# A change to a kernel

A Trainium2 kernel in raw Bass. Each change is traced through the code before it is run; then its result is given, and at the end why.

## The kernel

This version passes the check below. Parts that the changes do not touch are left out, as marked.

~~~python
from contextlib import ExitStack
import concourse.bass as bass
from concourse import mybir
F32 = mybir.dt.float32
F32R = mybir.dt.float32r
BF16 = mybir.dt.bfloat16
# ... lines 7 to 12 stand in the diff
P = 128
KIB = 1024
class Chain:
    def __init__(self, eng, sem):
        self.eng, self.sem, self.n = eng, sem, 0
# ... lines 18 to 21 left out
def gps_layer(nc, x, src, dst, W1, b1, gamma, beta, W2, b2, WqT, bq, WkT, bk, WvT, bv, WoT, bo,
              rwT, w1T, fb1, w2T, fb2, out):
    T, D = x.shape
    NB = -(-T // P)
    TP = NB * P
    LAST = T - (NB - 1) * P
    KC = D // P
    H = 8
    DH = D // H
    NPAIR = H // 2
    TILES = [(c, min(512, TP - c)) for c in range(0, TP, 512)]
    KTILES = [(c, min(512, T - c)) for c in range(0, T, 512)]
    NT = len(TILES)
    E = src.shape[0]
    EP = max(p for p in range(1, P + 1) if E % p == 0)
    EC = E // EP
# ... lines 38 to 46 stand in the diff
    FC = F // P
    CAP = 512
    NG = H * NB
    EPS_K, EPS_LN = 1e-6, 1e-5
    q_dram = nc.dram_tensor("q_scratch", [2, D, TP], F32, kind="Internal").ap()
# ... lines 52 to 58 stand in the diff
        def sem(name):
            return ctx.enter_context(nc.semaphore(name))
        ident = sb("ident", [P, P], F32)
        ones_m = sb("ones_m", [P, P], F32)
        head_ones = sb("head_ones", [P, P], F32)
        before = sb("before", [P, P], F32)
        iota_f = sb("iota_f", [P, P], F32)
        later = sb("later", [P, P], F32)
        key_pc = sb("key_pc", [P, EC], F32)
        key_off = sb("key_off", [P, EC], F32)
# ... lines 69 to 75 stand in the diff
        nt_a = sb("nt_a", [P, NB], F32)
        nt_i = sb("nt_i", [P, NB], I32)
        rowsum = sb("rowsum", [P, NG], F32)
        negr = sb("negr", [P, NG], F32)
        negmax = sb("negmax", [P, 2], F32)
        dinv = sb("dinv", [P, NB], F32)
        deg = sb("deg", [P, NB], F32)
        var_c = sb("var_c", [P, NB], F32)
        vecs = sb("vecs", [P, 4 * KC + FC], F32)
        bq_sb, bk_sb, gamma_sb, beta_sb = (vecs[:, r * KC:(r + 1) * KC] for r in range(4))
        fb1_sb = vecs[:, 4 * KC:4 * KC + FC]
        nbias = sb("nbias", [P, NB], F32)
        small = sb("small", [P, 2 * KC], F32)
        top8 = sb("top8", [P, NB, 8], F32)
        idx8 = sb("idx8", [P, NB, 8], U32)
        arena_base = -(-nc.sbuf_base // 64) * 64
        def at(name, kib, shape, dt):
            return nc.alloc_sbuf_tensor_at(name, shape, dt, offset=arena_base + int(kib * KIB))
        H1 = at("H1", 177, [P, NB, D], F32)
        VV = at("VV", 0, [P, H, NB, P], F32R)
        XT = [at("xt_hi", 40, [P, KC, TP], F32R), at("xt_lo", 60, [P, KC, TP], F32R)]
        WH = [[at(f"w{r}_{'hl'[k]}", 80 + 16 * r + 8 * k, [P, KC, D], F32R) for k in range(2)] for r in range(2)]
        WRAW = [at(f"wraw{r}", 112 + 8 * r, [P, KC, D], F32) for r in range(2)]
        X = at("X", 128, [P, NB, D], F32)
        QF = [at(f"qf{r}", 128 + 15 * r, [P, TP], F32) for r in range(2)]
        QH = [at(f"qh{r}", 133 + 15 * r, [P, TP], F32R) for r in range(2)]
        QL = [at(f"ql{r}", 138 + 15 * r, [P, TP], F32R) for r in range(2)]
        bv_all = at("bv_all", 158, [P, D], F32)
        b1_all = at("b1_all", 160, [P, D], F32)
        vt = at("vt", 162, [P, 2, D], F32)
        key_eq = at("key_eq", 166, [P, KCOLS, EP], BF16)
        krow = [at(f"krow{r}", 168 + 4 * r, [P, KCOLS * EP], F32) for r in range(2)]
        e_dst = at("e_dst", 148, [KR, KK, EP], I32)
        e_src = at("e_src", 149, [KR, KK, EP], I32)
        key_rows = at("key_rows", 150, [KR, KK, EP], F32)
        vec_rows = at("vec_rows", 151, [4 * KC + FC, P], F32)
        QS = [at(f"qs{r}", 0 + 20 * r, [P, 2, TP], F32R) for r in range(2)]
        KS = [at(f"ks{r}", 10 + 20 * r, [P, TP], F32R) for r in range(2)]
# ... lines 114 to 116 left out
        PR = [at(f"pr{r}", 90 + 5 * r, [P, TP], F32) for r in range(2)]
        OP = at("OP", 100, [P, NPAIR, TP], F32)
        OM = at("OM", 120, [P, NPAIR, TP], F32)
        ON = [at("on_hi", 40, [P, NPAIR, TP], F32R), at("on_lo", 60, [P, NPAIR, TP], F32R)]
        WO = [at("wo_hi", 0, [P, KC, D], F32R), at("wo_lo", 8, [P, KC, D], F32R)]
        WO_RAW = at("wo_raw", 140, [P, KC, D], F32)
        head_rows = at("head_rows", 155, [P, D], F32)
        sums_t = at("sums_t", 80, [H, TP], F32)
# ... lines 125 to 142 stand in the diff
        F1 = [at("f1_hi", 7, [P, KC, F], F32R), at("f1_lo", 11, [P, KC, F], F32R)]
        idxf = at("idxf", 15, [P, NB, 8], F32)
        F2_RAW = at("f2_raw", 36, [P, FC, D], F32)
        FB2 = [at("fb2_hi", 36, [1, D], F32R), at("fb2_lo", 38, [1, D], F32R)]
# ... lines 147 to 161 stand in the diff
        ps_flat = PS[:, :, :].rearrange("p a b -> p (a b)")
        const_done = sem("const_done")
        x_pad = sem("x_pad")
        x_in = [sem(f"x_in{b}") for b in range(NB)]
        bias_in = sem("bias_in")
        vec_in = sem("vec_in")
        vec_done = sem("vec_done")
        ln_ready = sem("ln_ready")
        edge_in = sem("edge_in")
        w_in = [sem(f"w_in{n}") for n in range(4)]
        w_hi = sem("w_hi")
        w_lo = sem("w_lo")
# ... lines 174 to 180 stand in the diff
        key_in = sem("key_in")
        krow_in = [sem(f"krow_in{r}") for r in range(2)]
        key_cmp = sem("key_cmp")
        idx_ready = sem("idx_ready")
        scat_done = [sem(f"scat_done{r}") for r in range(NCOPY)]
# ... lines 186 to 211 left out
        av_done = sem("av_done")
# ... lines 213 to 217 left out
        o_sum = sem("o_sum")
# ... lines 219 to 221 left out
        on_lo = sem("on_lo")
        wo_in = sem("wo_in")
        wo_hi = sem("wo_hi")
        wo_lo = sem("wo_lo")
        xr_in = sem("xr_in")
# ... lines 227 to 234 stand in the diff
        dr_ps = sem("dr_ps")
        dr_done = sem("dr_done")
        hs_hi = sem("hs_hi")
        hs_lo = sem("hs_lo")
        g_ps = sem("g_ps")
# ... lines 240 to 242 left out
        gr_lo = sem("gr_lo")
# ... lines 244 to 248 left out
        h2_hi = sem("h2_hi")
        h2_lo = sem("h2_lo")
# ... lines 251 to 254 left out
        x2t_hi = sem("x2t_hi")
        x2t_lo = sem("x2t_lo")
# ... lines 257 to 271 left out
        def blk(b):
            return slice(b * P, (b + 1) * P)
# ... lines 274 to 277 left out
        C_PARTS = [(0, 4), (4, 7), (7, NB)]
# ... lines 279 to 281 left out
        def row_bcast(v):
            return v.rearrange("(a n) -> a n", a=1).to_broadcast([P, v.shape[0]])
# ... lines 284 to 286 left out
        def _(sp):
# ... lines 288 to 303 left out
            def load_keys(n):
                if n >= 2:
                    sp.wait_ge(key_cmp, n - 1)
                rows = key_flat[n * KCOLS * EP:(n + 1) * KCOLS * EP]
                sp.dma_start(krow[n % 2][:, :], row_bcast(rows)).then_inc(krow_in[n % 2], 16)
# ... lines 309 to 314 left out
            def load_stack(h, slot, half):
                rows = bass.ds(h * DH, DH)
                part = slice(half * DH, (half + 1) * DH)
                sp.dma_start(QS[slot][part, :, :].bitcast(F32),
                             q_dram[:, rows, :].rearrange("l d t -> d l t")).then_inc(stack_in[slot], 16)
                sp.dma_start(KS[slot][part, :].bitcast(F32), k_dram[half, rows, :]).then_inc(stack_in[slot], 16)
            def load_values(h, slot):
                sp.dma_start(VS[slot][:, :, :].bitcast(F32).rearrange("p b d -> p (b d)"),
                             v_dram[:, bass.ds(h, 1), :].rearrange("p a n -> p (a n)")).then_inc(vs_in[slot], 16)
            for b in range(NB):
                sp.wait_ge(v_lo, b + 1)
                sp.dma_start(v_dram[:, :, blk(b)], VV[:, :, b, :].bitcast(F32)).then_inc(v_out, 16)
                if b >= 2:
                    load_keys(b)
            for j in range(2 * NPAIR):
                sp.wait_ge(qk_lo, NT * (j + 1))
                pr, d = j % NPAIR, (q_dram if j < NPAIR else k_dram)
                sp.dma_start(d[0, blk(pr), :], QH[j % 2][:, :].bitcast(F32)).then_inc(qk_out[j % 2], 16)
                sp.dma_start(d[1, blk(pr), :], QL[j % 2][:, :].bitcast(F32)).then_inc(qk_out[j % 2], 16)
                for n in range(KEY_V + KEY_QK[j] + 2, min(KEY_V + KEY_QK[j + 1] + 2, NKC)):
                    load_keys(n)
# ... lines 336 to 347 stand in the diff
            for b in range(NB):
                n = P if b < NB - 1 else LAST
                if b % 2 == 0:
                    sp.wait_ge(s_ready, 4 + b // 2)
                sp.dma_start(ACC[0:n, b, :], x[b * P:b * P + n, :]).then_inc(xr_in, 16)
            sp.wait_ge(s_ready, 9)
            sp.dma_start(WO_RAW[:, :, :], w_view(WoT)).then_inc(wo_in, 16)
            with sp.Fori(1, NPAIR) as p:
                for s in range(2):
                    for half in range(2):
                        sp.wait_ge(s_ready, (p - 1) * (2 * NB) + (s + 1) * NB + 2 * half)
                        load_stack(p * 2 + s, s, half)
# ... lines 360 to 372 stand in the diff
            sp.wait_ge(h2_ps, NB)
            sp.dma_start(RW_RAW[:, :, :], w_view(rwT)).then_inc(f_in, 16)
            sp.dma_start(F1_RAW[:, :, :], w_view(w1T)).then_inc(f_in, 16)
            sp.dma_start(F2_RAW[:, :, :], w_view(w2T)).then_inc(f_in, 16)
            sp.dma_start(fb2_row[:, :], fb2.rearrange("(a n) -> a n", a=1)).then_inc(f_in, 16)
# ... lines 378 to 383 left out
        def _(gp):
            link = Chain(gp, pool)
            nc.gpsimd.memset(X[:, NB - 1, :], 0.0).then_inc(x_pad, 1)
            nc.gpsimd.memset(zeros[:, :], 0.0).then_inc(zeros_set, 1)
            nc.gpsimd.memset(ones_m[:, :], 1.0)
            link(nc.gpsimd.iota(dump[:, :], pattern=[[0, 1]], base=CSIZE, channel_multiplier=1,
# ... lines 390 to 393 left out
            nc.gpsimd.memset(ident[:, :], 0.0)
            link(nc.gpsimd.memset(before[:, :], 1.0))
            nc.gpsimd.affine_select(out=ident[:, :], in_=ident[:, :], compare_op=ALU.not_equal, fill=1.0,
                                    base=0, pattern=[[-1, P]], channel_multiplier=1)
            nc.gpsimd.affine_select(out=before[:, :], in_=before[:, :], compare_op=ALU.is_gt, fill=0.0,
                                    base=0, pattern=[[1, P]], channel_multiplier=-1)
            nc.gpsimd.iota(iota_f[:, :], pattern=[[1, P]], base=0, channel_multiplier=0,
                           allow_small_or_imprecise_dtypes=True).then_inc(const_done, 1)
            gp.wait_ge(zeros_set, 1)
# ... lines 403 to 421 stand in the diff
            gp.wait_ge(ks_ps, 1)
            gp.wait_ge(qk_out[1], 32 * NPAIR)
            link(nc.gpsimd.memset(head_rows[:, :], 1.0))
            link(nc.gpsimd.affine_select(out=head_rows[:, :], in_=head_rows[:, :], compare_op=ALU.is_ge, fill=0.0,
                                         base=0, pattern=[[1, D]], channel_multiplier=-DH))
            nc.gpsimd.affine_select(out=head_rows[:, :], in_=head_rows[:, :], compare_op=ALU.is_ge, fill=0.0,
# ... lines 428 to 449 stand in the diff
        def _(act):
            def xt_high(b):
                act.wait_ge(xt_ps, b + 1)
                nc.scalar.activation(XT[0][:, :, bass.ds(b * P, P)],
                                     PS[:, bass.ds(b % 2, 1), :].rearrange("p a (c t) -> p (a c) t", c=KC),
                                     ACT.Copy).then_inc(xt_hi, 1)
            def v_high(b):
                act.wait_ge(v_biased, b + 1)
                nc.scalar.activation(VV[:, :, bass.ds(b, 1), 0:DH].rearrange("p h a d -> p (h a) d"),
                                     vt[:, bass.ds(b % 2, 1), :].rearrange("p a (h d) -> p (a h) d", h=H),
                                     ACT.Copy).then_inc(v_hi, 1)
# ... lines 461 to 464 left out
            def weight_high(n):
                for half in range(2):
                    c = slice(half * KC // 2, (half + 1) * KC // 2)
                    nc.scalar.activation(WH[n % 2][0][:, c, :], WRAW[n % 2][:, c, :], ACT.Copy).then_inc(w_hi, 1)
            act.dma_start(e_dst[:, :, :], dst.rearrange("(k r p) -> r k p", k=KK, p=EP)).then_inc(edge_in, 16)
            act.dma_start(e_src[:, :, :], src.rearrange("(k r p) -> r k p", k=KK, p=EP)).then_inc(edge_in, 16)
# ... lines 471 to 510 left out
            def exp_step(p, i):
# ... lines 512 to 515 left out
                nc.scalar.activation(PR[i % 2][:, 0:T], SN[i % 2][:, :], ACT.Exp, scale=-1.0,
                                     bias=negmax[:, i % 2:i % 2 + 1],
                                     accum_out=rowsum[:, bass.ds(g, 1)]).then_inc(p_exp, 1)
            def hi_step(p, i):
                g = p * (2 * NB) + i
                if i % 2 == 0 and not (first(p) and i < 4):
                    act.wait_ge(av_done, p * NB + i // 2 - 1)
                for part, (b0, b1) in enumerate(PARTS):
                    act.wait_ge(pt_ps, g * 2 + (part + 1))
                    nc.scalar.activation(PT[i // 2 % 2][0][:, b0:b1, (i % 2) * P:(i % 2 + 1) * P], pt_banks(b0, b1),
                                         ACT.Copy).then_inc(pt_hi, 1)
            def out_step(p, k):
                a, m = ((OP, OM) if k < NB // 2 else (OM, OP))
                cols = slice((k % (NB // 2)) * 2 * P, (k % (NB // 2) + 1) * 2 * P)
                act.wait_ge(av_done, p * NB + k + 1)
                keep, move = ((slice(0, DH), slice(DH, P)) if k < NB // 2 else (slice(DH, P), slice(0, DH)))
                nc.scalar.activation(one(OP[keep, bass.ds(p, 1), cols]), PS[keep, 6 + k % 2, 0:2 * P], ACT.Copy)
                nc.scalar.activation(one(OM[keep, bass.ds(p, 1), cols]), PS[move, 6 + k % 2, 0:2 * P],
                                     ACT.Copy).then_inc(o_out, 1)
# ... lines 535 to 565 left out
            nc.scalar.activation(WO[0][:, :, :], WO_RAW[:, :, :], ACT.Copy).then_inc(wo_hi, 1)
            act.wait_ge(rt_ps, 1)
            nc.scalar.activation(sums_t[:, :], ps_flat[0:H, 3 * 512:3 * 512 + TP], ACT.Copy).then_inc(rt_done, 1)
            act.wait_ge(av_done, NG // 2)
            for t, (c0, w) in enumerate(TILES):
# ... lines 571 to 584 stand in the diff
                        scaled(b)
            act.wait_ge(dd_ready, len(C_PARTS))
            for b in range(*C_PARTS[-1]):
                scaled(b)
            def roots_row(part):
                b0, b1 = ROOTS[part]
                act.wait_ge(rt_ps, 2 + part)
                nc.scalar.activation(roots_t[:, b0 * P:b1 * P], ps_flat[0:1, 6 * 512:6 * 512 + (b1 - b0) * P],
                                     ACT.Copy).then_inc(rt_done, 1)
            def roots_spread(t):
                c0, w = TILES[t]
                act.wait_ge(dr_ps, t + 1)
                nc.scalar.activation(dinv_all[:, c0:c0 + w], PS[:, 7 - t % 2, 0:w], ACT.Copy).then_inc(dr_done, 1)
# ... lines 598 to 602 left out
            nc.scalar.activation(W2H[0][:, :, :], W2_RAW[:, :, :], ACT.Copy).then_inc(w2_hi, 1)
            act.wait_ge(hs_lo, NB)
            for c in range(KC):
                act.wait_ge(bn_done, max(c, 1))
                scale, bias = small[:, c:c + 1], small[:, KC + c:KC + c + 1]
                nc.scalar.activation(GR[0][:, c, :], G[:, c, :], ACT.Relu, scale=scale, bias=bias)
                nc.scalar.activation(G[:, c, :], G[:, c, :], ACT.Relu, scale=scale, bias=bias).then_inc(gr_relu, 1)
            act.wait_ge(g_ps, KC * NT)
            with act.Fori(0, NB) as b:
                act.wait_ge(h2_b, b + 1)
                nc.scalar.activation(one(H2[0][:, bass.ds(b, 1), :]), one(ht[:, bass.ds(b % 2, 1), :]), ACT.Copy,
                                     scale=dinv[:, bass.ds(b, 1)]).then_inc(h2_hi, 1)
            act.wait_ge(f_in, 64)
            for raw, hi in ((RW_RAW, RW[0]), (F1_RAW, F1[0]), (F2_RAW, F2[0])):
                nc.scalar.activation(hi[:, :, :], raw[:, :, :], ACT.Copy).then_inc(f_hi, 1)
            nc.scalar.activation(ones_r[:, :], ones_m[0:1, :], ACT.Copy)
            act.wait_ge(f_lo, 3)
            nc.scalar.activation(FB2[0][:, :], fb2_row[:, :], ACT.Copy).then_inc(f_hi, 1)
            def x2t_high(b):
                act.wait_ge(x2t_ps, b + 1)
                nc.scalar.activation(X2T[0][:, :, blk(b)], PS[:, 2 + b % 2, :].rearrange("p (c t) -> p c t", c=KC),
                                     ACT.Copy).then_inc(x2t_hi, 1)
            def gelu(t, f):
                n, (c0, w) = FC * t + f, TILES[t]
                act.wait_ge(u_ps, n + 1)
                nc.scalar.activation(HF[:, f, c0:c0 + w], PS[:, (6, 7, 0)[n % 3], 0:w], ACT.Gelu,
                                     bias=fb1_sb[:, f:f + 1]).then_inc(u_gelu, 1)
                act.wait_ge(u_gelu, n + 1)
                nc.scalar.activation(HFH[0][:, f, c0:c0 + w], HF[:, f, c0:c0 + w], ACT.Copy).then_inc(u_hi, 1)
# ... lines 632 to 638 left out
            for t in (1, 2):
                for f in range(FC):
                    gelu(t, f)
            act.wait_ge(mk_done, 2)
            for b in range(NB):
                nc.scalar.activation(EL[:, b, :], LG[:, b, :], ACT.Exp, bias=l1neg[:, b:b + 1],
                                     accum_out=zsum[:, b:b + 1]).then_inc(el_done, 1)
        @block.vector
        def _(ve):
            V = nc.vector
            link = Chain(ve, dve)
            def rsqrt(out_t, in_t, n):
                t, ti = nt_a[:, 0:n], nt_i[:, 0:n]
                link(V.tensor_scalar(ti, in_t.bitcast(I32), 1, None, ALU.logical_shift_right))
                link(V.tensor_scalar(out_t.bitcast(I32), ti, float(-0x5F3759DF), -1.0, ALU.add, ALU.mult))
                for _ in range(3):
                    link(V.scalar_tensor_tensor(t, out_t, -0.5, out_t, ALU.mult, ALU.mult))
                    link(V.tensor_tensor(t, t, in_t, ALU.mult))
                    link(V.scalar_tensor_tensor(out_t, t, 1.5, out_t, ALU.add, ALU.mult))
            def ln_stats(b0, b1, src_of, arrived):
# ... lines 659 to 665 left out
                link(V.tensor_scalar(var_c[:, b0:b1], ln_mv[:, b0:b1, 1], EPS_LN, None, ALU.add))
                rsqrt(rstd[:, b0:b1], var_c[:, b0:b1], b1 - b0)
            def layernorm(b0, b1, src_of, dst_of, free, arrived, done):
                ln_stats(b0, b1, src_of, arrived)
                for b in range(b0, b1):
                    free(b)
                    V.tensor_scalar(dst_of(b), src_of(b), ln_mv[:, b, 0:1], rstd[:, b:b + 1],
                                    ALU.subtract, ALU.mult).then_inc(done, 1)
# ... lines 674 to 676 left out
            def ln_factors(b0, b1):
                ln_stats(b0, b1, lambda b: X[:, b, :], lambda b: ve.wait_ge(x_in[b], 16))
                V.scalar_tensor_tensor(nbias[:, b0:b1], ln_mv[:, b0:b1, 0], -1.0, rstd[:, b0:b1],
                                       ALU.mult, ALU.mult).then_inc(ln_ready, 1)
            ve.wait_ge(edge_in, 32)
            V.scalar_tensor_tensor(key_rows[:, :, :], e_dst[:, :, :], float(TP), e_src[:, :, :],
                                   ALU.mult, ALU.add).then_inc(key_made, 1)
            layernorm_1(0, 2)
            ve.wait_ge(const_done, 1)
            link(V.tensor_scalar(later[:, :], before[:, :], 256.0, 1.0, ALU.mult, ALU.add))
            ve.wait_ge(key_ps, 1)
            link(V.tensor_copy(key_pc[0:EP, :], PS[0:EP, 7, 0:EC]))
            V.tensor_copy(vecs[:, :], PS[:, 7, EC:EC + 4 * KC + FC]).then_inc(vec_done, 1)
            link(V.tensor_scalar(key_off[0:EP, :], key_pc[0:EP, :], dump[0:EP, :], None, ALU.subtract))
            def compare_keys(n):
                ve.wait_ge(krow_in[n % 2], 16 * (n // 2 + 1))
                for i in range(KCOLS):
                    c = n * KCOLS + i
                    last = V.scalar_tensor_tensor(key_eq[0:EP, i, :], krow[n % 2][0:EP, i * EP:(i + 1) * EP],
                                                  key_pc[0:EP, c:c + 1], later[0:EP, 0:EP], ALU.is_equal, ALU.mult,
                                                  accum_out=key_sum[0:EP, c:c + 1])
                last.then_inc(key_cmp, 1)
                ve.wait_ge(key_cmp, n + 1)
                if n + 1 in IDX_CHUNKS:
# ... lines 701 to 706 stand in the diff
                for half in range(2):
                    c = slice(half * KC // 2, (half + 1) * KC // 2)
                    ve.wait_ge(w_hi, 2 * n + half + 1)
                    last = V.tensor_tensor(WH[n % 2][1][:, c, :], WRAW[n % 2][:, c, :],
                                           WH[n % 2][0][:, c, :].bitcast(F32), ALU.subtract)
# ... lines 712 to 717 left out
            def v_bias(b):
                ve.wait_ge(v_ps, b + 1)
                V.tensor_tensor(one(vt[:, bass.ds(b % 2, 1), :]), one(PS[:, bass.ds(b % 2 + 2, 1), :]), bv_all[:, :],
                                ALU.add).then_inc(v_biased, 1)
            def h1_bias(b):
                ve.wait_ge(h1_ps, b + 1)
                V.tensor_tensor(one(H1[:, bass.ds(b, 1), :]), one(PS[:, bass.ds(b % 2 + 4, 1), :]), b1_all[:, :],
                                ALU.add).then_inc(h1_done, 1)
# ... lines 726 to 769 left out
            link(V.tensor_scalar(negr[:, :], PS[:, 6, 0:NG], EPS_K, None, ALU.add))
            link(V.reciprocal(negr[:, :], negr[:, :]))
            link(V.tensor_scalar(negr[:, :], negr[:, :], -1.0, None, ALU.mult))
            def first(p):
                return type(p) is int and p == 0
            def neg_step(p, i):
# ... lines 776 to 779 left out
                V.tensor_scalar(SN[i % 2][:, :], ps_flat[:, 0:T], negr[:, bass.ds(g, 1)], None, ALU.mult, ALU.min,
                                accum_out=negmax[:, i % 2:i % 2 + 1]).then_inc(s_neg, 1)
            def lo_step(p, i):
                g = p * (2 * NB) + i
                q = slice((i % 2) * P, (i % 2 + 1) * P)
                for part, (b0, b1) in enumerate(PARTS):
                    ve.wait_ge(pt_hi, g * 2 + (part + 1))
                    V.tensor_tensor(PT[i // 2 % 2][1][:, b0:b1, q], pt_banks(b0, b1),
                                    PT[i // 2 % 2][0][:, b0:b1, q].bitcast(F32), ALU.subtract).then_inc(pt_lo, 1)
            def pair_sum(p):
                ve.wait_ge(o_out, NB * p + NB)
                V.tensor_tensor(one(OP[:, bass.ds(p, 1), :]), one(OP[:, bass.ds(p, 1), :]), one(OM[:, bass.ds(p, 1), :]),
                                ALU.add).then_inc(o_sum, 1)
            def att_steps(p):
                for i in range(2 * NB):
# ... lines 795 to 797 left out
                    if first(p) and i >= NB:
                        if i == NB:
                            ve.wait_ge(xr_in, 16 * (NB + 1))
                        V.tensor_tensor(ACC[:, i - NB, :], ACC[:, i - NB, :], bo_all[:, :], ALU.add).then_inc(xr_b, 1)
# ... lines 802 to 806 left out
            for s in range(2):
                V.memset(PR[s][:, T:TP], 0.0).then_inc(p_pad, 1)
# ... lines 809 to 814 left out
            ve.wait_ge(p_exp, NG)
            V.reciprocal(rowsum[:, :], rowsum[:, :]).then_inc(rinv_done, 1)
            pair_sum(NPAIR - 1)
            ve.wait_ge(o_sum, NPAIR)
            def normalise(t, p):
                n, (c0, w) = NPAIR * t + p, TILES[t]
                ve.wait_ge(r_ps, n + 1)
                V.tensor_tensor(OP[:, p, c0:c0 + w], PS[:, n % 3, 0:w], OP[:, p, c0:c0 + w], ALU.mult).then_inc(on_f, 1)
# ... lines 823 to 828 left out
            for n, (t, p) in enumerate(steps):
                normalise(t, p)
                if n == 1:
                    ve.wait_ge(wo_hi, 1)
                    V.tensor_tensor(WO[1][:, :, :], WO_RAW[:, :, :], WO[0][:, :, :].bitcast(F32),
                                    ALU.subtract).then_inc(wo_lo, 1)
# ... lines 835 to 837 left out
            def acc_add(b):
                ve.wait_ge(wo_ps, b + 1)
                V.tensor_tensor(one(ACC[:, bass.ds(b, 1), :]), one(PS[:, bass.ds(b % 4 + 4, 1), :]),
                                one(ACC[:, bass.ds(b, 1), :]), ALU.add).then_inc(acc_done, 1)
            ve.wait_ge(xr_b, 1)
            def roots(part):
                b0, b1 = C_PARTS[part]
                ve.wait_ge(ct_ready, sum(e - a for a, e in C_PARTS[:part + 1]))
                rsqrt(dinv[:, b0:b1], deg[:, b0:b1], b1 - b0)
                V.tensor_scalar(deg[:, b0:b1], dinv[:, b0:b1], 1.0, None, ALU.mult).then_inc(dd_ready, 1)
            ve.wait_ge(xr_b, NB)
            def scaled_low(part):
                for b in range(*C_PARTS[part]):
# ... lines 851 to 869 stand in the diff
            ve.wait_ge(dr_done, NT)
            def channel_stats(c):
                for t, (c0, w) in enumerate(TILES):
                    n = NT * c + t
                    ve.wait_ge(g_ps, n + 1)
                    V.tensor_tensor(G[:, c, c0:c0 + w], PS[:, n % 8, 0:w], dinv_all[:, c0:c0 + w],
                                    ALU.mult).then_inc(g_done, 1)
                ve.wait_ge(g_done, NT * (c + 1))
                for t, (c0, w) in enumerate(KTILES):
                    last = V.bn_stats(ln_st[:, t, :], G[:, c, c0:c0 + w])
                link(last)
                link(V.bn_aggr(ln_mv[:, c, :], ln_st[:, 0:NT, :]))
            def batch_norm(c0, c1):
                c, cb = slice(c0, c1), slice(KC + c0, KC + c1)
                link(V.tensor_scalar(var_c[:, c], ln_mv[:, c, 1], EPS_LN, None, ALU.add))
                rsqrt(rstd[:, c], var_c[:, c], c1 - c0)
                link(V.tensor_tensor(small[:, c], gamma_sb[:, c], rstd[:, c], ALU.mult))
                link(V.tensor_tensor(small[:, cb], ln_mv[:, c, 0], small[:, c], ALU.mult))
                V.tensor_tensor(small[:, cb], beta_sb[:, c], small[:, cb], ALU.subtract).then_inc(bn_done, 1)
            def relu_low(c):
                ve.wait_ge(gr_relu, c + 1)
                V.tensor_tensor(GR[1][:, c, :], G[:, c, :], GR[0][:, c, :].bitcast(F32), ALU.subtract).then_inc(gr_lo, 1)
# ... lines 892 to 902 left out
            def h2_bias(b):
                ve.wait_ge(h2_ps, b + 1)
                V.tensor_tensor(one(ht[:, bass.ds(b % 2, 1), :]), one(PS[:, bass.ds((b + 4) % 8, 1), :]), b2_all[:, :],
                                ALU.add).then_inc(h2_b, 1)
            def h2_low(b):
                ve.wait_ge(h2_hi, b + 1)
                V.scalar_tensor_tensor(one(H2[1][:, bass.ds(b, 1), :]), one(ht[:, bass.ds(b % 2, 1), :]),
                                       dinv[:, bass.ds(b, 1)], one(H2[0][:, bass.ds(b, 1), :]).bitcast(F32),
                                       ALU.mult, ALU.subtract).then_inc(h2_lo, 1)
# ... lines 912 to 914 left out
            with ve.Fori(2, NB) as b:
                ve.wait_ge(h2_lo, b - 1)
# ... lines 917 to 924 left out
            def x2_add(b):
                ve.wait_ge(a2_ps, b + 1)
                V.scalar_tensor_tensor(ACC[:, b, :], PS[:, (6, 7, 0, 1)[b % 4], :], dinv[:, b:b + 1], ACC[:, b, :],
                                       ALU.mult, ALU.add).then_inc(x2_done, 1)
            def x2t_low(b):
                ve.wait_ge(x2t_hi, b + 1)
                V.tensor_tensor(X2T[1][:, :, blk(b)], PS[:, 2 + b % 2, :].rearrange("p (c t) -> p c t", c=KC),
                                X2T[0][:, :, blk(b)].bitcast(F32), ALU.subtract).then_inc(x2t_lo, 1)
# ... lines 933 to 936 left out
            def hidden_low(t):
                c0, w = TILES[t]
                for f in range(FC):
                    ve.wait_ge(u_hi, FC * t + f + 1)
                    V.tensor_tensor(HFH[1][:, f, c0:c0 + w], HF[:, f, c0:c0 + w], HFH[0][:, f, c0:c0 + w].bitcast(F32),
# ... lines 942 to 962 left out
            def route(b0, b1, bank):
# ... lines 964 to 972 left out
                V.tensor_scalar(l1neg[:, b0:b1], top8[:, b0:b1, 0], -1.0, None, ALU.mult)
                link(V.tensor_copy(idxf[:, b0:b1, :], idx8[:, b0:b1, :]))
                V.tensor_tensor(MK[:, b0:b1, :], cols.to_broadcast([P, n, NE]),
                                idxf[:, b0:b1, 0:1].to_broadcast([P, n, NE]), ALU.is_equal)
                link(V.tensor_tensor(EL[:, b0:b1, :], cols.to_broadcast([P, n, NE]),
                                     idxf[:, b0:b1, 1:2].to_broadcast([P, n, NE]), ALU.is_equal))
                link(V.tensor_tensor(MK[:, b0:b1, :], MK[:, b0:b1, :], EL[:, b0:b1, :], ALU.add))
                for b in range(max(b0, 1), b1):
                    last = V.tensor_tensor(MR[:, b, :], MR[:, b - 1, :], MK[:, b - 1, :], ALU.add)
# ... lines 982 to 992 left out
            V.scalar_tensor_tensor(mr_f[:, 0:512], PS[:, 4, :], float(CAP), mk_f[:, 0:512], ALU.is_lt, ALU.mult)
            link(V.scalar_tensor_tensor(mr_f[:, 512:NB * NE], PS[:, 5, 0:NB * NE - 512], float(CAP),
                                        mk_f[:, 512:NB * NE], ALU.is_lt, ALU.mult))
            ve.wait_ge(el_done, NB)
            link(V.tensor_tensor(MR[:, :, :], MR[:, :, :], EL[:, :, :], ALU.mult))
            V.reciprocal(zsum[:, :], zsum[:, :])
            link(V.tensor_reduce(gate[:, :], MR[:, :, :], AX_X, ALU.add))
            link(V.tensor_tensor(gate[:, :], gate[:, :], zsum[:, :], ALU.mult))
            for b in range(NB):
                ve.wait_ge(y_ps, b + 1)
                V.scalar_tensor_tensor(ACC[:, b, :], PS[:, (1, 2, 3, 6, 7, 0)[b % 6], :], gate[:, b:b + 1], ACC[:, b, :],
                                       ALU.mult, ALU.add).then_inc(y_done, 1)
        @block.tensor
        def _(pe):
# ... lines 1007 to 1012 left out
            pe.wait_ge(const_done, 1)
            def transpose_x(b):
# ... lines 1015 to 1017 left out
                for c in range(KC):
                    last = nc.tensor.transpose(PS[:, b % 2, c * P:(c + 1) * P], X[:, b, c * P:(c + 1) * P], ident[:, :])
                last.then_inc(xt_ps, 1)
            pe.wait_ge(key_made, 1)
            for k in range(KK):
                nc.tensor.transpose(PS[0:EP, 7, k * KR:(k + 1) * KR], key_rows[:, k, :], ident[0:KR, 0:KR])
            pe.wait_ge(vec_in, 16 * 5)
            nv = 4 * KC + FC
            nc.tensor.transpose(PS[:, 7, EC:EC + nv], vec_rows[:, :], ident[0:nv, 0:nv]).then_inc(key_ps, 1)
            transpose_x(0)
            transpose_x(1)
            for b in range(NB):
                pe.wait_ge(xt_lo, b + 1)
                for n, (ready, used) in enumerate(((v_ps, v_biased), (h1_ps, h1_done))):
# ... lines 1032 to 1035 left out
                    product(PS[:, 2 + 2 * n + b % 2, :], [([XT[l][:, c, blk(b)] for l in range(2)],
# ... lines 1037 to 1041 left out
            def key_sums(j):
                pe.wait_ge(qk_act, NT * (j + 1))
                for b in range(NB):
                    g = 2 * NB * (j - NPAIR) + b
                    last = MM(PS[:, 6, g:g + NB + 1:NB], QF[j % 2][:, blk(b)], head_ones[:, DH - 1:DH + 1],
# ... lines 1047 to 1051 left out
            for j in range(2 * NPAIR):
# ... lines 1053 to 1055 left out
                for t, (c0, w) in enumerate(TILES):
# ... lines 1057 to 1059 left out
                    product(PS[:, n % 4, 0:w], [([wh[l][:, c, blk(j % NPAIR)] for l in range(2)],
# ... lines 1061 to 1067 left out
            def scores(p, i):
# ... lines 1069 to 1073 left out
                for part in range(2):
                    for t, (c0, w) in enumerate(KTILES):
                        last = MM(PS[:, t, 0:w], QS[s][:, part, blk(i % NB)], KS[s][:, c0:c0 + w],
                                  start=part == 0, stop=part == 1)
                last.then_inc(s_ready, 1)
            def transposes(p, i):
# ... lines 1080 to 1083 left out
                for part, (b0, b1) in enumerate(PARTS):
                    if not (first(p) and i == 0):
                        pe.wait_ge(pt_lo, g * 2 - (1 - part))
                    for b in range(b0, b1):
                        last = nc.tensor.transpose(PS[:, 3 + b // 4, b % 4 * P:(b % 4 + 1) * P], PR[i % 2][:, blk(b)],
                                                   ident[:, :])
                    last.then_inc(pt_ps, 1)
            def values(p, k, half):
# ... lines 1092 to 1097 left out
                for b in range(half * NB // 2, (half + 1) * NB // 2):
                    for part in range(2):
                        last = MM(PS[:, 6 + k % 2, 0:2 * P], VS[k // (NB // 2)][:, b, :], PT[k % 2][part][:, b, :],
                                  start=b == 0 and part == 0, stop=b == NB - 1 and part == 1)
                if half == 1:
                    last.then_inc(av_done, 1)
# ... lines 1104 to 1124 left out
            pe.wait_ge(pt_lo, 2 * NG)
            pe.wait_ge(rinv_done, 1)
            for b in range(NB):
                last = nc.tensor.transpose(ps_flat[0:H, 3 * 512 + b * P:3 * 512 + (b + 1) * P], rowsum[:, b:NG:NB], ident[:, :])
            last.then_inc(rt_ps, 1)
            def spread_sums(t):
                c0, w = TILES[t]
                for p in range(NPAIR):
# ... lines 1133 to 1135 left out
                    MM(PS[:, n % 3, 0:w], head_rows[0:H, blk(p)], sums_t[:, c0:c0 + w], start=True, stop=True).then_inc(r_ps, 1)
            def project(b0, b1):
                for b in range(b0, b1):
# ... lines 1139 to 1141 left out
                    product(PS[:, 4 + b % 4, :], [([ON[l][:, c, blk(b)] for l in range(2)],
# ... lines 1143 to 1147 left out
            pe.wait_ge(wo_lo, 1)
            pe.wait_ge(o_out, NG // 2)
# ... lines 1150 to 1152 left out
            def turn_roots(part):
                b0, b1 = ROOTS[part]
                pe.wait_ge(dd_ready, 2 + part)
                for b in range(b0, b1):
                    last = nc.tensor.transpose(ps_flat[0:1, 6 * 512 + (b - b0) * P:6 * 512 + (b - b0 + 1) * P],
                                               dinv[:, b:b + 1], ident[:, :])
# ... lines 1159 to 1162 left out
            def agg1(n, b):
                c, (c0, w) = n // NT, TILES[n % NT]
                for l in range(2):
                    last = MM(PS[:, n % 8, 0:w], HS[l][:, b, c * P:(c + 1) * P], CTR[b][:, c0:c0 + w],
# ... lines 1167 to 1169 left out
            for b in range(NB):
                pe.wait_ge(ct_ready, b + 1)
                pe.wait_ge(hs_lo, b + 1)
# ... lines 1173 to 1195 left out
            def h2_part(b, c):
                for k, (i, j) in enumerate(((0, 0), (0, 1), (1, 0))):
                    last = MM(PS[:, (b + 4) % 8, :], GR[i][:, c, blk(b)], W2H[j][:, c, :],
# ... lines 1199 to 1203 left out
            for c in range(KC):
                pe.wait_ge(gr_lo, c + 1)
# ... lines 1206 to 1214 left out
            def agg2(b):
# ... lines 1216 to 1219 left out
                for d in range(NB):
                    if b == 0:
                        pe.wait_ge(h2_lo, d + 1)
                    for l in range(2):
                        last = MM(PS[:, A2_BANKS[b % 4], :], CTR[d][:, blk(b)], H2[l][:, d, :],
                                  start=d == 0 and l == 0, stop=d == NB - 1 and l == 1)
                last.then_inc(a2_ps, 1)
            def transpose_x2(b):
                pe.wait_ge(xn2_ready, b + 1)
                if b >= 2:
                    pe.wait_ge(x2t_lo, b - 1)
                for c in range(KC):
                    last = nc.tensor.transpose(PS[:, 2 + b % 2, c * P:(c + 1) * P], XN[b % 4][:, c * P:(c + 1) * P],
                                               ident[:, :])
                last.then_inc(x2t_ps, 1)
            def logits(b):
                pe.wait_ge(x2t_lo, b + 1)
                if b == 0:
                    pe.wait_ge(f_lo, 3)
                product(PS[:, 4 + b // 8, b % 8 * NE:(b % 8 + 1) * NE],
                        [([X2T[l][:, c, blk(b)] for l in range(2)], [RW[l][:, c, :] for l in range(2)])
                         for c in range(KC)]).then_inc(lg_ps, 1)
            U_BANKS = (6, 7, 0)
            def hidden(t, f):
                n, (c0, w) = FC * t + f, TILES[t]
                pe.wait_ge(x2t_lo, (c0 + w) // P)
# ... lines 1246 to 1253 left out
            def ffn_out(b):
                if b >= 6:
                    pe.wait_ge(y_done, b - 5)
                elif b >= 3:
                    pe.wait_ge(u_gelu, FC * NT)
                pe.wait_ge(u_lo, FC * (b // 4 + 1))
# ... lines 1260 to 1329 left out
~~~

## The check

Each version is built for the chip and then run in the instruction-level simulator with its race detector on. The run must end, and the outputs must be finite and agree with the reference within bounds. A version can fail by a data race, a semaphore race, a deadlock, NaN or inf, wrong values, a read of memory that it has not written, or a refusal by the build. The simulator fills memory that was never written with NaN and refuses most reads of bytes that still belong to an earlier tile.

## Change 1, to the kernel above

~~~diff
--- before.py
+++ after.py
@@ -7,6 +7,7 @@
 FP16 = mybir.dt.float16
 I32 = mybir.dt.int32
 U32 = mybir.dt.uint32
+U16 = mybir.dt.uint16
 ALU = mybir.AluOpType
 ACT = mybir.ActivationFunctionType
 AX_X = mybir.AxisListType.X
@@ -38,9 +39,10 @@
     KR = max(r for r in range(1, P + 1) if EC % r == 0)
     KK = EC // KR
     KCOLS = 8
-    ZW = 640
+    ZW = 1280
     NKC = EC // KCOLS
-    NCOPY = 2
+    NCOPY = 3
+    FILLS = 2
     CSIZE = TP * TP
     NE = rwT.shape[1]
     F = w1T.shape[1]
@@ -52,7 +54,7 @@
     k_dram = nc.dram_tensor("k_scratch", [2, D, TP], F32, kind="Internal").ap()
     v_dram = nc.dram_tensor("v_scratch", [P, H, NB * P], F32, kind="Internal").ap()
     key_dram = nc.dram_tensor("key_scratch", [EC, EP], F32, kind="Internal").ap()
-    c_dram = [nc.dram_tensor(f"count_scratch{r}", [CSIZE + P, 1], F32, kind="Internal").ap() for r in range(NCOPY)]
+    c_dram = [nc.dram_tensor(f"count_scratch{r}", [CSIZE + P, 1], U16, kind="Internal").ap() for r in range(NCOPY)]
     with ExitStack() as ctx:
         def sb(name, shape, dt):
             return ctx.enter_context(nc.sbuf_tensor(name, shape, dt))
@@ -69,7 +71,8 @@
         key_sum = sb("key_sum", [P, EC], F32)
         key_idx = sb("key_idx", [P, EC], I32)
         dump = sb("dump", [P, 1], F32)
-        zeros = sb("zeros", [P, ZW], F32)
+        zeros = sb("zeros", [P, ZW], U16)
+        key_val = sb("key_val", [P, EC], U16)
         ln_mv = sb("ln_mv", [P, NB, 2], F32)
         ln_st = sb("ln_st", [P, NB, 6], F32)
         rstd = sb("rstd", [P, NB], F32)
@@ -125,18 +128,18 @@
         bo_all = at("bo_all", 148, [P, D], F32)
         ACC = at("ACC", 157, [P, NB, D], F32)
         CT_AT = [16, 21, 26, 31, 85, 90, 95, 140, 145, 150]
-        CT = [at(f"ct{b}", CT_AT[b], [P, TP], F32) for b in range(NB)]
+        CL = [[at(f"cl{n}_{r}", 120 + 7.5 * n + 2.5 * r, [P, TP], U16) for r in range(NCOPY)] for n in range(2)]
         CTR = [at(f"ctr{b}", CT_AT[b], [P, TP], F32R) for b in range(NB)]
-        HS = [at("hs_hi", 120, [P, NB, D], F32R), at("hs_lo", 177, [P, NB, D], F32R)]
+        HS = [at("hs_hi", 100, [P, NB, D], F32R), at("hs_lo", 177, [P, NB, D], F32R)]
         W2H = [at("w2_hi", 0, [P, KC, D], F32R), at("w2_lo", 8, [P, KC, D], F32R)]
         dinv_all = at("dinv_all", 36, [P, TP], F32)
         W2_RAW = at("w2_raw", 41, [P, KC, D], F32)
         b2_all = at("b2_all", 49, [P, D], F32)
         ht = at("ht", 51, [P, 2, D], F32)
         roots_t = at("roots_t", 80, [1, TP], F32)
-        G = at("G", 100, [P, KC, TP], F32)
-        GR = [at("gr_hi", 55, [P, KC, TP], F32R), at("gr_lo", 100, [P, KC, TP], F32R)]
-        H2 = [at("h2_hi", 120, [P, NB, D], F32R), at("h2_lo", 177, [P, NB, D], F32R)]
+        G = at("G", 55, [P, KC, TP], F32)
+        GR = [at("gr_hi", 120, [P, KC, TP], F32R), at("gr_lo", 55, [P, KC, TP], F32R)]
+        H2 = [at("h2_hi", 100, [P, NB, D], F32R), at("h2_lo", 177, [P, NB, D], F32R)]
         RW_RAW = at("rw_raw", 0, [P, KC, NE], F32)
         RW = [at("rw_hi", 1, [P, KC, NE], F32R), at("rw_lo", 2, [P, KC, NE], F32R)]
         F1_RAW = at("f1_raw", 3, [P, KC, F], F32)
@@ -147,15 +150,15 @@
         F2 = [at("f2_hi", 40, [P, FC, D], F32R), at("f2_lo", 44, [P, FC, D], F32R)]
         MK = at("MK", 48, [P, NB, NE], F32)
         XN = [at(f"xn{r}", kib, [P, D], F32) for r, kib in enumerate((51, 53, 75, 77))]
-        X2T = [at("x2t_hi", 55, [P, KC, TP], F32R), at("x2t_lo", 100, [P, KC, TP], F32R)]
+        X2T = [at("x2t_hi", 55, [P, KC, TP], F32R), at("x2t_lo", 120, [P, KC, TP], F32R)]
         ones_r = at("ones_r", 79, [1, P], F32R)
         gate = at("gate", 79.5, [P, NB], F32)
         zsum = at("zsum", 79.625, [P, NB], F32)
         l1neg = at("l1neg", 79.75, [P, NB], F32)
         fb2_row = at("fb2_row", 80, [1, D], F32)
         LG = at("LG", 82, [P, NB, NE], F32)
-        HF = at("HF", 120, [P, FC, TP], F32)
-        HFH = [at("hf_hi", 130, [P, FC, TP], F32R), at("hf_lo", 140, [P, FC, TP], F32R)]
+        HF = at("HF", 100, [P, FC, TP], F32)
+        HFH = [at("hf_hi", 110, [P, FC, TP], F32R), at("hf_lo", 140, [P, FC, TP], F32R)]
         EL = at("EL", 150, [P, NB, NE], F32)
         MR = at("MR", 152.5, [P, NB, NE], F32)
         PS = ctx.enter_context(nc.psum_tensor("PS", [P, 8, 512], F32))
@@ -174,7 +177,7 @@
         dve = sem("dve_step")
         pool = sem("pool_step")
         zeros_set = sem("zeros_set")
-        fill_out = [sem(f"fill_out{r}") for r in range(NCOPY)]
+        fill_out = [sem(f"fill_out{r}") for r in range(2)]
         key_made = sem("key_made")
         key_out = sem("key_out")
         key_ps = sem("key_ps")
@@ -227,8 +230,8 @@
         xr_b = sem("xr_b")
         wo_ps = sem("wo_ps")
         acc_done = sem("acc_done")
-        ct_in = [[sem(f"ct_in{r}_{b}") for b in range(NB)] for r in range(NCOPY)]
-        ct_self = sem("ct_self")
+        ct_in = [sem(f"ct_in{n}") for n in range(2)]
+        ct_sum = sem("ct_sum")
         ct_ready = sem("ct_ready")
         deg_done = sem("deg_done")
         dd_ready = sem("dd_ready")
@@ -336,12 +339,14 @@
                 if j == NPAIR + 1:
                     sp.wait_ge(v_out, 16 * NB)
                     sp.wait_ge(qk_out[0], 32 * (NPAIR // 2 + 1))
-                    for h in range(2):
-                        load_stack(h, h, 0)
-                        load_stack(h, h, 1)
-                        load_values(h, h)
+                    load_stack(0, 0, 0)
+                    load_stack(0, 0, 1)
+                    load_values(0, 0)
             sp.wait_ge(qk_out[0], 32 * NPAIR)
             sp.wait_ge(qk_out[1], 32 * NPAIR)
+            load_stack(1, 1, 0)
+            load_stack(1, 1, 1)
+            load_values(1, 1)
             sp.wait_ge(s_ready, 4)
             sp.wait_ge(x_pad, 2)
             sp.dma_start(bo_all[:, :], row_bcast(bo)).then_inc(xr_in, 16)
@@ -360,13 +365,16 @@
                     sp.wait_ge(av_done, (p - 1) * NB + (s + 1) * (NB // 2))
                     load_values(p * 2 + s, s)
             sp.wait_ge(av_done, NG // 2)
-            sp.wait_ge(scat_done[0], 16 * len(range(0, EC, NCOPY)))
+            sp.wait_ge(o_sum, NPAIR)
+            for r in range(NCOPY):
+                sp.wait_ge(scat_done[r], 16 * len(range(r, EC, NCOPY)))
             for b in range(NB):
-                if b == 7:
-                    sp.wait_ge(wo_lo, 1)
-                    sp.wait_ge(xr_b, NB)
-                sp.dma_start(CT[b][:, :], c_dram[0][b * P * TP:(b + 1) * P * TP, :].rearrange("(p s) a -> p (s a)", p=P)
-                             ).then_inc(ct_in[0][b], 16)
+                if b >= 2:
+                    sp.wait_ge(ct_ready, b - 1)
+                for r in range(NCOPY):
+                    sp.dma_start(CL[b % 2][r][:, :],
+                                 c_dram[r][b * P * TP:(b + 1) * P * TP, :].rearrange("(p s) a -> p (s a)", p=P)
+                                 ).then_inc(ct_in[b % 2], 16)
             sp.wait_ge(acc_done, NB)
             sp.dma_start(W2_RAW[:, :, :], w_view(W2)).then_inc(w2_in, 16)
             sp.dma_start(b2_all[:, :], row_bcast(b2)).then_inc(w2_in, 16)
@@ -403,19 +411,26 @@
             gp.wait_ge(w_in[0], 16)
             gp.wait_ge(w_in[1], 16)
             for r in range(NCOPY):
-                gp.dma_start(c_dram[r][0:CSIZE, :].rearrange("(p c k) a -> p c (k a)", p=P, k=ZW),
-                             zeros[:, None, :].to_broadcast([P, CSIZE // (P * ZW), ZW])).then_inc(fill_out[r], 16)
+                rows = c_dram[r][0:CSIZE, :].rearrange("(p c k) a -> p c (k a)", p=P, k=ZW)
+                n = CSIZE // (P * ZW * FILLS)
+                for k in range(FILLS):
+                    m = r * FILLS + k
+                    if m >= 2:
+                        gp.wait_ge(fill_out[m % 2], 16 * (m // 2))
+                    gp.dma_start(rows[:, k * n:(k + 1) * n, :],
+                                 zeros[:, None, :].to_broadcast([P, n, ZW])).then_inc(fill_out[m % 2], 16)
             def scatter(c):
                 if c % KCOLS == 0 and c // KCOLS in IDX_CHUNKS:
                     gp.wait_ge(idx_ready, IDX_CHUNKS.index(c // KCOLS) + 1)
                 r = c % NCOPY
                 if c < NCOPY:
-                    gp.wait_ge(fill_out[r], 16)
+                    for m in range(2):
+                        gp.wait_ge(fill_out[m], 16 * (r + 1) * FILLS // 2)
                 else:
                     gp.wait_ge(scat_done[r], 16 * (c // NCOPY))
                 nc.gpsimd.indirect_dma_start(
                     out=c_dram[r], out_offset=bass.IndirectOffsetOnAxis(ap=key_idx[0:EP, c:c + 1], axis=0),
-                    in_=key_sum[0:EP, c:c + 1], in_offset=None, compute_op=ALU.add).then_inc(scat_done[r], 16)
+                    in_=key_val[0:EP, c:c + 1], in_offset=None, compute_op=ALU.add).then_inc(scat_done[r], 16)
             for c in range(0, 64):
                 scatter(c)
             gp.wait_ge(h1_done, NB)
@@ -428,22 +443,6 @@
                                     base=DH - 1, pattern=[[-1, D]], channel_multiplier=DH).then_inc(head_rows_done, 1)
             for c in range(64, EC):
                 scatter(c)
-            def add_copy(r, b):
-                gp.wait_ge(ct_in[r - 1][b], 16)
-                gp.dma_start(CT[b][:, :], c_dram[r][b * P * TP:(b + 1) * P * TP, :].rearrange("(p s) a -> p (s a)", p=P),
-                             accum_op=ALU.add).then_inc(ct_in[r][b], 16)
-            def add_self(b):
-                gp.wait_ge(ct_in[NCOPY - 1][b], 16)
-                nc.gpsimd.tensor_tensor(CT[b][:, blk(b)], CT[b][:, blk(b)], ident[:, :], ALU.add).then_inc(ct_self, 1)
-            gp.wait_ge(const_done, 1)
-            for r in range(1, NCOPY):
-                gp.wait_ge(scat_done[r], 16 * len(range(r, EC, NCOPY)))
-            for b0, b1 in C_PARTS:
-                for r in range(1, NCOPY):
-                    for b in range(b0, b1):
-                        add_copy(r, b)
-                for b in range(b0, b1):
-                    add_self(b)
         def one(ap3):
             return ap3.rearrange("p a d -> p (a d)")
         @block.scalar
@@ -571,14 +570,9 @@
                 for p in range(NPAIR):
                     act.wait_ge(on_f, NPAIR * t + p + 1)
                     nc.scalar.activation(ON[0][:, p, c0:c0 + w], OP[:, p, c0:c0 + w], ACT.Copy).then_inc(on_hi, 1)
-            def count_round(k):
-                act.wait_ge(ct_self, k + 1)
-                nc.scalar.activation(CTR[k][:, :], CT[k][:, :], ACT.Copy, accum_out=deg[:, k:k + 1]).then_inc(ct_ready, 1)
             def scaled(b):
                 nc.scalar.activation(HS[0][:, b, :], H1[:, b, :], ACT.Copy, scale=dinv[:, b:b + 1]).then_inc(hs_hi, 1)
             for part, blocks in enumerate(C_PARTS):
-                for b in range(*blocks):
-                    count_round(b)
                 if part > 0:
                     act.wait_ge(dd_ready, part)
                     for b in range(*C_PARTS[part - 1]):
@@ -701,6 +695,7 @@
                     c = slice(IDX_CHUNKS[IDX_CHUNKS.index(n + 1) - 1] * KCOLS, (n + 1) * KCOLS)
                     link(V.scalar_tensor_tensor(key_off[0:EP, c], key_sum[0:EP, c], 200.0, key_off[0:EP, c],
                                                 ALU.is_lt, ALU.mult))
+                    V.tensor_copy(key_val[0:EP, c], key_sum[0:EP, c])
                     V.tensor_scalar(key_idx[0:EP, c], key_off[0:EP, c], dump[0:EP, :], None,
                                     ALU.add).then_inc(idx_ready, 1)
             def weight_low(n):
@@ -851,19 +846,32 @@
                     ve.wait_ge(hs_hi, b + 1)
                     V.scalar_tensor_tensor(HS[1][:, b, :], H1[:, b, :], dinv[:, b:b + 1], HS[0][:, b, :].bitcast(F32),
                                            ALU.mult, ALU.subtract).then_inc(hs_lo, 1)
-            for b in range(4):
-                acc_add(b)
-            roots(0)
-            acc_add(4)
-            acc_add(5)
-            scaled_low(0)
-            acc_add(6)
-            roots(1)
-            acc_add(7)
-            scaled_low(1)
-            acc_add(8)
+            def add_copies(b):
+                ve.wait_ge(ct_in[b % 2], 16 * NCOPY * (b // 2 + 1))
+                V.tensor_tensor(CL[b % 2][2][:, blk(b)], CL[b % 2][2][:, blk(b)], ident[:, :], ALU.add)
+                V.tensor_tensor(CL[b % 2][0][:, :], CL[b % 2][0][:, :], CL[b % 2][1][:, :], ALU.add).then_inc(ct_sum, 1)
+            def count(b):
+                if b == 7:
+                    ve.wait_ge(wo_lo, 1)
+                    ve.wait_ge(xr_b, NB)
+                ve.wait_ge(ct_sum, b + 1)
+                V.scalar_tensor_tensor(CTR[b][:, :], CL[b % 2][0][:, :], 1.0, CL[b % 2][2][:, :], ALU.mult, ALU.add,
+                                       accum_out=deg[:, b:b + 1]).then_inc(ct_ready, 1)
+            ve.wait_ge(av_done, NG // 2)
+            acc_add(0)
+            acc_add(1)
+            add_copies(0)
+            for b in range(NB):
+                if b + 1 < NB:
+                    add_copies(b + 1)
+                if b + 2 < NB:
+                    acc_add(b + 2)
+                count(b)
+                if b + 1 in (C_PARTS[0][1], C_PARTS[1][1]):
+                    part = [e for a, e in C_PARTS].index(b + 1)
+                    roots(part)
+                    scaled_low(part)
             roots(2)
-            acc_add(9)
             scaled_low(2)
             ve.wait_ge(w2_hi, 1)
             V.tensor_tensor(W2H[1][:, :, :], W2_RAW[:, :, :], W2H[0][:, :, :].bitcast(F32), ALU.subtract).then_inc(w2_lo, 1)
~~~

### Trace

1. Hunks in order.
   - `U16` alias added.
   - `ZW` 640→1280, `NCOPY` 2→3, `FILLS = 2`.
   - `c_dram` becomes three U16 tensors.
   - `zeros` becomes U16; `key_val` U16 is new.
   - The `CT` staging is dropped. `CL[2][3]` U16 sits at 120 to 135 KiB.
   - `HS[0]` and `H2[0]` move 120→100, `G` 100→55, `GR` to 120/55, `X2T[1]` to 120, `HF` to 100, `HFH[0]` to 110.
   - `fill_out` has two semaphores, `ct_in` two; `ct_sum` replaces `ct_self`.
   - SP: head 1's stack and values load later; the count loads become three per block.
   - Pool: chunked fills, scatter of `key_val`, and no `add_copy`/`add_self`.
   - ScalarE: `count_round` is gone.
   - VectorE: `key_val` copy, `add_copies`, `count`, and a new order of `acc_add`, `roots`, `scaled_low`.

2. Sizes. `CT_AT` has ten entries, so NB=10 and TP=1280. CSIZE = 1,638,400. One fill has n = 1638400/(128·1280·2) = 5 groups, two fills make the 10 groups of `rows`. `zeros` was 640·4 = 2560 B and is 1280·2 = 2560 B. `key_val` adds 2·EC bytes. EC+4·KC+FC columns must fit one PSUM bank, and `e_dst` has 1 KiB, so EC is at most 256 when EP is near 128; the growth is at most about half a KiB. The arena ends at base + 197 KiB. E is not printed, so the total cannot be formed exactly.

3. Do the fills finish before the scatters? m = 2r+k. m=0,1 go at once; m=2 waits `fill_out[0]` ≥ 16, m=4 waits ≥ 32. Each semaphore has one fill in flight. Scatter r waits both at 16(r+1): r=0 needs m 0,1; r=2 needs 48 on both, m 4,5. Scatter c=3 waits `scat_done[0]` ≥ 16, c=64 (r=1) ≥ 16·21, which matches c=1,4,...,61, 21 scatters. Closed.

4. Is `key_val` written before its scatter, and does it hold the value? `V.tensor_copy(key_val..., key_sum...)` follows `key_cmp` ≥ n+1 and covers the same slice as `key_idx`, whose instruction raises `idx_ready`. VectorE is strict FIFO by the Trainium skill's advanced details page, so the later instruction's increment stands behind the copy. The largest sum is about 128 + 256·127 < 65536. Kept counts are below 200. Sums of 200 or more go to `CSIZE + p`, distinct per partition and never loaded, so a wrap there reaches no output. Source and destination are both U16, so no cast occurs. By the Trainium skill accumulation is a SWDGE feature, and this one is on Pool.

5. SP's moved stack. `load_stack(1, 1, ...)` now follows both `qk_out` waits and precedes `s_ready` ≥ 4. Those four scores use head 0 (i < NB), loaded earlier. The `v_out` wait that frees `VV` remains ahead. Each slot's increments keep their number and order. No cycle arises.

6. Who last used 120 to 135 KiB? `OM` is there, read last by `pair_sum(3)`, which raises `o_sum` to 4. SP waits `o_sum` ≥ NPAIR, then all three `scat_done` counts, before its first load. Both the SBUF and DRAM sides are ordered.

7. `CL` rotation. Block 0: three DMAs, `ct_in[0]` = 48; `add_copies(0)` waits 48. Block 2 is issued after `ct_ready` ≥ 1, that is after `count(0)`; its wait is 96. Block 9 waits `ct_ready` ≥ 8, `count(7)`, and VectorE waits 240 on `ct_in[1]`. Can increments of two blocks mix? Each wait is for the full total of everything issued, so no. `add_copies(b+1)` precedes `count(b)` and needs only `count(b-1)`, already issued: no deadlock.

8. `count(b)` reads slot 0, slot 2. The identity add into slot 2 carries no increment, but the slot 0 add directly behind it raises `ct_sum`, and `count` waits for it. The skill's VectorE page says a same-engine read-after-write is not made safe by DRAIN; here the semaphore and one intervening instruction stand. Inputs are U16 with F32 `ident`, and VectorE computes in FP32, converting its streams. `deg` accumulates in F32 with the same `accum_out` form that sums in `compare_keys`. The identity goes in once, in `blk(b)`, as `add_self` did.

9. `CTR` writes by VectorE. Blocks 0 to 6 at 16–36 and 85–100 KiB lie over attention buffers; `ve.wait_ge(av_done, NG // 2)` = 40 stands before. `CTR[7]` at 140 lies over `WO_RAW`, 8 and 9 over its tail and `bo_all`; `count(7)` waits `wo_lo` and `xr_b` ≥ NB. `sums_t` ends at 85. Closed.

10. `HS[0]` at 100–120 replaces `OP`. ScalarE writes after `dd_ready` ≥ 1, raised by VectorE after its normalise work and its `ON` remainder. `G` at 55–75 replaces `ON`: its first write follows all ten `acc_add` calls, each behind `wo_ps`. `W2_RAW` at 41–49, `b2_all` 49–51, `ht` 51–55 and `XN` at 51–55 and 75–79 do not touch it.

11. Later moves. `GR[0]` at 120–140 falls over `CL`, dead after `count(9)`, and ends where `CTR[7]` starts. `GR[1]` stays in place over `G`. `H2[0]` again shares `HS[0]`'s address, `X2T` again covers the two `GR` tiles, though hi now covers what was lo; both `GR` halves are read by the same `h2_part` products before `h2_ps` completes. `HF` and `HFH[0]` lie over `H2[0]` as earlier, at 100–120, clear of `X2T[1]`.

12. Does the new VectorE order deadlock? Before `roots(0)` come acc 0–5, before `roots(1)` acc 0–8, before `roots(2)` all. `acc_add(8)` needs PE to project block 8 before `turn_roots(0)`, which waits `dd_ready` ≥ 2. The calls of `project` and `turn_roots` are left out; the definition of `turn_roots` stands below the projection section. `scaled_low(0)` needs `hs_hi` = 4, which ScalarE gives after `dd_ready` ≥ 1. ScalarE no longer waits on counts there. SP's `acc_done` wait follows all loads. No printed cycle.

13. Weighing. The riskiest new access is the SP load into `CL` over `OM`, closed by `sp.wait_ge(o_sum, NPAIR)`, with its reuse closed by `ct_ready` ≥ b-1. What stays open is the left-out PE order and acceptance of U16 accumulation and mixed dtypes by the build. The forecast is a pass.

Verdict before the run: it passes the check (chance of passing: 75 in 100).

### Result

The version read memory that it had not written, or went out of bounds.

~~~text
RuntimeError: Attempt to read data for DRAM tensor count_scratch0 accessed memory that's uninitialized
~~~

## Trying a fix

The message names a read of `count_scratch0`, which is `c_dram[0]`, at bytes never written. The tensor has `CSIZE + P` = 1,638,528 rows. Both fills of a copy go through `rows`, cut from `[0:CSIZE, :]`, and cover 10 groups of 128 · 1280 = 1,638,400 rows. The last 128 rows stay unwritten. `scatter` sends sums of 200 or more there, and its `compute_op=ALU.add` reads the destination first. Those rows were unfilled in the printed F32 code too; the change to `U16` is likely what exposed the read, because 16-bit integers have no NaN to carry. A repair can zero the last rows of all three copies before any scatter. A separate fill keeps the grouping of `rows` and the counts on `fill_out` unchanged.

~~~diff
--- before.py
+++ after.py
@@ -179,4 +179,5 @@
         zeros_set = sem("zeros_set")
         fill_out = [sem(f"fill_out{r}") for r in range(2)]
+        dump_out = sem("dump_out")
         key_made = sem("key_made")
         key_out = sem("key_out")
@@ -411,4 +412,8 @@
             gp.wait_ge(w_in[0], 16)
             gp.wait_ge(w_in[1], 16)
+            for r in range(NCOPY):
+                gp.dma_start(c_dram[r][CSIZE:CSIZE + P, :].rearrange("(a n) b -> a (n b)", a=1),
+                             zeros[0:1, 0:P]).then_inc(dump_out, 16)
+            gp.wait_ge(dump_out, 16 * NCOPY)
             for r in range(NCOPY):
                 rows = c_dram[r][0:CSIZE, :].rearrange("(p c k) a -> p c (k a)", p=P, k=ZW)
~~~

Each copy gets zeros in its last 128 rows, and Pool waits for 48, the full total of three transfers, before the large fills and all scatters. The rows become readable, and the new semaphore fits into a pool that lost 18 `ct_in` semaphores. The space total is unchanged. The open risks are a fault hidden behind this one, such as the U16 accumulate, the mixed dtypes in `add_copies` or the left-out PE order, and they lower the chance more than the patch does. Chance of passing: 77 in 100.

The patched version passed the check.

The run confirms that zeroed spill rows end the refusal; it was not run on a chip, and the `U16` explanation stays untested. The accumulates now read written bytes, but no output depends on those bytes, so the patch quiets the check and changes no result on a chip. `gp.wait_ge(dump_out, 16 * NCOPY)` gives up overlap with the large fills, which no printed dependence asks for; before the first scatter would do. No hunk was tested alone.

## Why change 1 failed

The deciding rule is that an accumulating DMA reads its destination and writes it later, from the Trainium skill's DMA page; that the simulator refuses the read rests on the message. Before the change no printed line protected these rows either. Only the checker objects: SP loads stop at `CSIZE`, so by the code leftover values in the spill rows reach no output on a chip.

The trace in hindsight. Step 4 stopped short. It noted that sums of 200 or more go to `CSIZE + p`, "distinct per partition and never loaded, so a wrap there reaches no output". That holds for the SP loads and the output, but it left out the read by the accumulate itself. Step 3 counted the semaphores of the fills correctly, but never compared their extent, `c_dram[r][0:CSIZE, :]`, with the `[CSIZE + P, 1]` declaration. Those two lines, the scatter's `compute_op=ALU.add` and the retyping of `c_dram` to `U16` showed an accumulate into unwritten integer rows before the run.

Step 4 also credits VectorE's strict FIFO to the wrong page; the skill's TensorE and PSUM pages state it. Step 13 left U16 accumulation open as a question for the build, not for the rows being read; the pass of the patched version shows that the build and the simulator accept it. Step 9 places block 9 over the tail of `WO_RAW` and `bo_all`, but `CTR[9]` starts at 150 KiB, where `bo_all` ends; only block 8 lies over those two. That slip has no part in the failure.

To carry over. For an accumulating scatter of any element type, compare the initialised extent with every index the scatter can produce, spill rows included, since the accumulate reads them and the simulator may refuse that read.
